# A change to a kernel

A Trainium2 kernel in raw Bass. Each change is traced through the code before it is run; then its result is given, and at the end why.

## The inputs

From the reference program:

~~~python
kernel_name = 'mk_gnn_resnorm_d1_gnn_r8_4e3f2a'
~~~

The reference program's inputs, by name, type and shape:

~~~text
x: float32 [1250, 768]
src: int32 [20000]
dst: int32 [20000]
L0_gnn_W1: float32 [768, 2048]
L0_gnn_att_src1: float32 [4, 512]
L0_gnn_att_dst1: float32 [4, 512]
L0_gnn_b1: float32 [2048]
L0_gnn_W2: float32 [2048, 768]
L0_gnn_att_src2: float32 [1, 768]
L0_gnn_att_dst2: float32 [1, 768]
L0_gnn_b2: float32 [768]
~~~

## The kernel

This version passes the check below. Parts that the changes do not touch are left out, as marked.

~~~python
from contextlib import ExitStack
import concourse.bass as bass
from concourse import mybir
F32 = mybir.dt.float32
F32R = mybir.dt.float32r
BF16 = mybir.dt.bfloat16
U16 = mybir.dt.uint16
I32 = mybir.dt.int32
ALU = mybir.AluOpType
ACT = mybir.ActivationFunctionType
AX = mybir.AxisListType
RMAX = bass.bass_isa.ReduceOp.max
N = 1250
E = 20000
B = 125
NB = N // B
PAIRS = E // (2 * B)
D = 768
H = 4
HC = 512
KD = D // 128
HID = H * HC
KC = HID // 128
KH = KC // 2
W2E = 6
WR = 6
DH = D // 2
SLOPE = 0.2
UP = 1 / SLOPE - 1
EPS = 1e-5
MASKED = -1.0e30
BANK = 512
BB = 4
CW = BB * B
TCH = [(0, BB), (BB, 2 * BB), (2 * BB, NB)]
SLOTS = E // B
G = 7
GF = 3
HB = 8
PADS = SLOTS + G - 1
XA0 = 576
STEPS = -(-SLOTS // G)
WD = (42, 42, 41)
WS = (0, 42, 84)
NW = 3 * NB
WM = 10 * 42
LG = 8
LV, LA = 18, 2
WQ = 4
PACK = 256
TR = 3
WRING = 3
XL = 2
XP = 112
XW = 11
FS = 8
FU = 16
FE = FU - FS
CT = 8
WSPL = 26
WROW = 21
XR = 3
GT = NB // 2
GN = GT * B
NG = 2 * H
CHUNKS = NG * NB
PR = 3
ER = 2
MR = 3
SPLIT = (260, 258, 256, 254, 252)
ONES = 2
# ... lines 72 to 74 left out
QP = 3
QW = 2 * B
RP = ((0, 112), (112, B))
RS = 16 * len(RP)
CUT = ((256, 512), (254, 512), (254, 508), (250, 510), (252, 504))
PLACE = (((0, 0), (0, 1), (1, 0)), ((1, 1), (2, 0), (3, 0)), ((2, 1), (3, 1), (4, 0)), ((4, 1), (5, 0), (6, 0)),
# ... lines 81 to 87 left out
def in_bank(t):
    return HC + ONES - SPLIT[t]
def win_cols(w):
    return NB * WD[w % 3]
def folds(w):
    return range(FS, FS + 2) if w == 0 else range(FS + 1 + w, min(FS + 2 + w, FU + 1))
def win_base(w):
    return B * (w // 3) + WS[w % 3]
def gat_kernel(nc, x, src, dst, W1, as1, ad1, b1, W2, as2, ad2, b2, out):
    xT_d = nc.dram_tensor("xT_scratch", (NB, 128, 2, KD * B), F32, kind="Internal").ap()
    rows_d = nc.dram_tensor("rows_scratch", (2 * H, N), F32, kind="Internal").ap()
    g_d = nc.dram_tensor("shift_scratch", (H, NB, B), F32, kind="Internal").ap()
    nb_d = nc.dram_tensor("mask_scratch", (NB, B, N), BF16, kind="Internal").ap()
    s2_d = nc.dram_tensor("score2_scratch", (NB, B), F32, kind="Internal").ap()
    hid_d = nc.dram_tensor("hidden_scratch", (N, HID), F32, kind="Internal").ap()
    with ExitStack() as ctx:
        def sem(name):
            return ctx.enter_context(nc.semaphore(name))
        cursor = [((nc.sbuf_base + 31) // 32) * 32]
        top = [cursor[0]]
        def sb(name, shape, dt):
            size = 1
            cursor[0] = (cursor[0] + 31) // 32 * 32
            for s in shape[1:]:
                size *= s
            size *= {F32: 4, F32R: 4, I32: 4, BF16: 2, U16: 2}[dt]
            t = nc.alloc_sbuf_tensor_at(name, shape, dt, offset=cursor[0])
            cursor[0] += ((size + 31) // 32) * 32
            top[0] = max(top[0], cursor[0])
            return t
        C = sb("counts", [B, NB, N], U16)
# ... lines 119 to 223 left out
        cursor[0] = base0
        W2p = sb("W2p", [128, KC, 2, D], F32R)
        cursor[0] = xr_at
        w2raw = sb("w2raw", [128, 6, D], F32)
# ... lines 228 to 275 left out
        PS = ctx.enter_context(nc.psum_tensor("ps", [128, 8, BANK], F32))
# ... lines 277 to 373 left out
        hid_done = sem("hid_done")
        w2_hi = sem("w2_hi")
        w2_lo_p = sem("w2_lo_p")
        w2_lo = sem("w2_lo")
        ht_ps = sem("ht_ps")
# ... lines 379 to 396 left out
        def count_bank(s, c):
            return PS[0:B, 2 + 3 * s + c, 0:(TCH[c][1] - TCH[c][0]) * B]
        def make_bank(j):
            return PS[0:B, 6 + j % 2, :]
        def acc_big(t):
            return PS[0:B, t, 0:in_bank(t)]
        def acc_small(t):
            lo = 0 if t == 0 else in_bank(t - 1)
            return PS[0:B, GT if t == 0 else t - 1, lo:lo + SPLIT[t]]
# ... lines 406 to 420 left out
        def ag_at(c):
            q, b = c // NB, c % NB
            return (NB + GT - 1) * q + (b + 1 if b < NB - 1 else NB + GT - 1)
        def ag_block(q, t):
            return (NB + GT - 1) * q + NB + t
        def ag2_at(c):
            return c + 1 if c < NB - 1 else NB + GT - 1
        def all_stored(eng, j):
            eng.wait_ge(hid_stored[j % GT], RS * (NG - 1 + j // GT))
        def win_bank(w):
            return PS[0:B, w % WRING, 0:win_cols(w)]
        block = ctx.enter_context(nc.Block())
        def w2_raw(c):
            if c in (13, 15):
                return w2late[:, c // 2 - 6, :]
            return w2raw[:, {12: 1, 14: 0}.get(c, c % 6), :]
        def w2_lo_done(eng, c):
            if c < W2F:
                eng.wait_ge(w2_lo_p, c + 1)
            else:
                eng.wait_ge(w2_lo, c - W2F + 1)
        def h2_banks(s):
            return PS[0:B, 2 * s:2 * s + 2, 0:DH]
        def ht_banks(half):
            return ((6, 7), (4, 5))[half]
        def ht_part(half, part, a):
            return hT[half][:, part, a * KH // 2:(a + 1) * KH // 2, :].rearrange("p k n -> p (k n)")
# ... lines 448 to 460 left out
        def at_slot(first, i, v):
            return nc.s_assert_within(first + G * i + v, 0, PADS - 1,
                                      skip_runtime_bounds_check_because="a window's steps end with the padding")
        def chunk_of(c):
            return c // NB // 2, c // NB % 2, c % NB
        def pslot(c):
            return pbuf[:, c % PR, :] if c < CHUNKS else pbuf2[:, c % PR, :]
        def hi_slot(c):
            return PThi[:, c % PR, :] if c < CHUNKS else PT2[(c - CHUNKS) % PR2][:, 0, :]
        def lo_slot(c):
            return PTlo[:, c % PR, :] if c < CHUNKS else PT2[(c - CHUNKS) % PR2][:, 1, :]
        def act_relu(act, c):
            h, g, b = chunk_of(c)
            if c >= PR:
                act.wait_ge(pt_lo, c - PR + 1)
            src, bias = (drow, s_up[:, h, b:b + 1]) if h < H else (drow2, s2_up[:, b:b + 1])
            if h < H and b == 0:
                act.wait_ge(ld_drow[g], RS * (h + 1))
            act.activation(pslot(c), src[:, g * GN:(g + 1) * GN], ACT.Relu, scale=UP, bias=bias).then_inc(z_done, 1)
        def pool_add(pool, c):
            h, g, b = chunk_of(c)
            pool.wait_ge(z_done, c + 1)
            if h == 0:
                pool.wait_ge(gbc_sb, 1)
            elif h < H and b == 0:
                pool.wait_ge(ld_grow[g], RS * h)
            elif h == H:
                pool.wait_ge(g2_sb, 1)
                if g == 1:
                    pool.wait_ge(g2_sb, 2)
            src = grow if h < H else grow2
            pool.tensor_tensor(pslot(c), pslot(c), src[:, g * GN:(g + 1) * GN], ALU.add).then_inc(e_done, 1)
        def act_exp(act, c):
            h, g, b = chunk_of(c)
            act.wait_ge(e_done, c + 1)
            bias = s_sl[:, h, b:b + 1] if h < H else s2_sl[:, b:b + 1]
            act.activation(pslot(c), pslot(c), ACT.Exp, scale=SLOPE, bias=bias).then_inc(p_done, 1)
        def dve_counts(dve, c):
            h, g, b = chunk_of(c)
            dve.wait_ge(p_done, c + 1)
            dve.scalar_tensor_tensor(pslot(c), pslot(c), 1.0, C[:, b, g * GN:(g + 1) * GN], ALU.min, ALU.mult).then_inc(pc_done, 1)
        def act_hi(act, c):
            act.wait_ge(pc_done, c + 1)
            if PR <= c < CHUNKS:
                act.wait_ge(ag, ag_at(c - PR))
            if c >= CHUNKS + PR2:
                act.wait_ge(ag2, ag2_at(c - CHUNKS - PR2))
            act.activation(hi_slot(c), pslot(c), ACT.Copy).then_inc(pt_hi, 1)
        def dve_lo(dve, c):
            dve.wait_ge(pt_hi, c + 1)
            dve.tensor_tensor(lo_slot(c), pslot(c), hi_slot(c).bitcast(F32), ALU.subtract).then_inc(pt_lo, 1)
        def dve_shift(dve, h, dcol):
            lo, hi = h * NB, (h + 1) * NB
            dve.wait_ge(mx_done if h < H else mx_all, hi if h < H else QP)
            dve.scalar_tensor_tensor(mneg[:, lo:hi], mx[:, lo:hi], -1.0, dcol, ALU.mult, ALU.subtract).then_inc(m_neg, 1)
            dve.wait_ge(m_neg, h + 1)
            dve.scalar_tensor_tensor(negm[:, lo:hi], mneg[:, lo:hi], SLOPE, mneg[:, lo:hi], ALU.mult, ALU.min).then_inc(m_sb, 1)
            dve.wait_ge(m_sb, h + 1)
            dve.scalar_tensor_tensor(gcol[:, lo:hi], negm[:, lo:hi], 1 / SLOPE, dcol, ALU.mult, ALU.add).then_inc(g_done, 1)
        @block.sync
        def _(sp):
# ... lines 522 to 533 left out
            def load_w1(h):
                sp.dma_start(w1raw[:], W1[:, h * HC:(h + 1) * HC].rearrange("(k p) c -> p k c", p=128)
                             ).then_inc(ld_w1, 16)
            def store_nb(b):
                sp.wait_ge(nbs_done, b + 1)
                for lo, hi in RP:
                    sp.dma_start(nb_d[b, lo:hi, :], nbs[b % 2][lo:hi, :]).then_inc(nb_stored[b % 2], 16)
# ... lines 541 to 549 left out
            def load_nb(h, b):
                i = NB * h + b
                if i >= MR:
                    sp.wait_ge(mx_done, i - MR + 1)
                if h == 0:
                    sp.wait_ge(nb_stored[b % 2], RS * (b // 2 + 1) if b != 2 else RS * NB // 2)
                if i == 2:
                    sp.wait_ge(nb_stored[1], RS * NB // 2)
                for lo, hi in RP:
                    sp.dma_start(nbm[lo:hi, i % MR, :], nb_d[b, lo:hi, :]).then_inc(ld_nb[i % MR], 16)
            def spread_row(row, count):
                return row.rearrange("(o n) -> o n", o=1).broadcast_to([count, row.shape[0]])
            def load_drow(h, g):
                if h > 0:
                    sp.wait_ge(z_done, 2 * NB * (h - 1) + NB * (g + 1))
                for lo, hi in RP:
                    sp.dma_start(drow[lo:hi, g * GN:(g + 1) * GN], spread_row(rows_d[H + h, g * GN:(g + 1) * GN], hi - lo)
                                 ).then_inc(ld_drow[g], 16)
            def load_grow(h, g):
                sp.wait_ge(e_done, 2 * NB * (h - 1) + NB * (g + 1))
                for lo, hi in RP:
                    sp.dma_start(grow[lo:hi, g * GN:(g + 1) * GN],
                                 spread_row(g_d[h].rearrange("b p -> (b p)")[g * GN:(g + 1) * GN], hi - lo)).then_inc(ld_grow[g], 16)
            def store_shift(h):
                sp.wait_ge(g_done, h + 1)
                for lo, hi in RP:
                    sp.dma_start(g_d[h].rearrange("b p -> p b")[lo:hi, :], gcol[lo:hi, h * NB:(h + 1) * NB],
                                 allow_slow_non_contiguous=True).then_inc(g_stored, 16)
                sp.wait_ge(g_stored, RS * h)
            def load_srow(h):
                if h > 0:
                    sp.wait_ge(mx_done, NB * h)
                for lo, hi in RP:
                    sp.dma_start(srow[lo:hi, :], spread_row(rows_d[h], hi - lo)).then_inc(ld_srow, 16)
            def load_xr(h, j):
                u = NB * (h - 1) + j
                if u >= XR:
                    sp.wait_ge(mk_done, NB + u - XR + 1)
                sp.dma_start(xr[:, u % XR, :, :].bitcast(F32), xT_d[j]).then_inc(ld_xr[u % XR], 16)
            def store_hid(n):
                h, j = n // NB, n % NB
                sp.wait_ge(hid_done, n + 1)
                for lo, hi in RP:
                    sp.dma_start(hid_d[j * B + lo:j * B + hi, h * HC:(h + 1) * HC], vbuf[lo:hi, n % GT, :]).then_inc(hid_stored[n % GT], 16)
            def load_w2(c):
                if 6 <= c < 12:
                    sp.wait_ge(w2_lo_p, c - 5)
                sp.dma_start(w2_raw(c), W2[128 * c:128 * c + 128, :]).then_inc(ld_w2[c % W2F], 16)
            def load_hb(b):
                all_stored(sp, b)
                if b >= 2:
                    sp.wait_ge(ht_ps, 2 * b - 2)
                for lo, hi in RP:
                    sp.dma_start(hblk[lo:hi, b % 2, :], hid_d[b * B + lo:b * B + hi, :]).then_inc(ld_hb[b % 2], 16)
# ... lines 604 to 658 left out
            for t in range(GT):
                store_hid(NB * (H - 1) + t)
                if 1 <= t < 3:
                    load_hb(t - 1)
            sp.wait_ge(w2_lo_p, 7)
            load_w2(14)
            sp.wait_ge(w2_lo_p, 8)
            load_w2(12)
            sp.wait_ge(v_done, H * NB)
# ... lines 668 to 675 left out
            def load_nb2(b):
                if b >= M2:
                    sp.wait_ge(mx_done, H * NB + b - M2 + 1)
                for lo, hi in RP:
                    sp.dma_start(nbm2[b % M2][lo:hi, :], nb_d[b, lo:hi, 0:N4]).then_inc(ld_nb2[b % M2], 16)
            def load_part(p):
                for lo, hi in RP:
                    sp.dma_start(nbp[p][lo:hi, :, :], nb_d[:, lo:hi, N4 + p * QW:N4 + (p + 1) * QW].rearrange("b p n -> p b n")
                                 ).then_inc(ld_nbp[p], 16)
            def store_s2(b):
                sp.wait_ge(al2_done, 2 * b + 1)
                for lo, hi in RP:
                    sp.dma_start(s2_d[b, lo:hi].rearrange("(p o) -> p o", o=1), al2[lo:hi, 0, b:b + 1], allow_slow_non_contiguous=True
                                 ).then_inc(s2_stored, 16)
            def load_s2(b):
                sp.wait_ge(s2_stored, RS * (b + 1))
                for lo, hi in RP:
                    sp.dma_start(arow2[lo:hi, b * B:(b + 1) * B], spread_row(s2_d[b], hi - lo)).then_inc(ld_s2[max(0, b // 2 - 1)], 16)
# ... lines 694 to 707 left out
                load_s2(b)
                if b == 4:
                    for i in range(M2, 2 * M2):
                        load_nb2(i)
                if b == 5:
                    for i in range(2 * M2, NB):
                        load_nb2(i)
            def load_xres(n):
                if n >= GT:
                    sp.wait_ge(y_b, n - GT + 1)
                for lo, hi in RP:
                    sp.dma_start(xres[n % GT][lo:hi, :], x[n * B + lo:n * B + hi, :]).then_inc(ld_xres[n % GT], 16)
            def store_out(n):
                if n < NB - 1:
                    sp.wait_ge(y_done, n + 1)
                    for lo, hi in RP:
                        sp.dma_start(out[n * B + lo:n * B + hi, :], y[lo:hi, n, :]).then_inc(out_stored, 16)
                else:
                    for a in range(2):
                        sp.wait_ge(y_done, n + 1 + a)
                        for lo, hi in RP:
                            sp.dma_start(out[n * B + lo:n * B + hi, a * DH:(a + 1) * DH], y[lo:hi, n, a * DH:(a + 1) * DH]
                                         ).then_inc(out_stored, 16)
            sp.wait_ge(al2_done, 2 * NB)
            sp.wait_ge(h2_ps, 2 * NB)
            for lo, hi in RP:
                sp.dma_start(b2row[lo:hi, :], spread_row(b2, hi - lo)).then_inc(ld_b2, 16)
            sp.wait_ge(g_done, H + 1)
            for n in range(NB):
                load_xres(n)
            for n in range(NB):
                store_out(n)
            sp.wait_ge(out_stored, RS * (NB + 1))
        @block.gpsimd
        def _(pool):
            pool.memset(ident[:], 0.0).then_inc(consts, 1)
            pool.iota(colid[:], [[1, N]], base=0, channel_multiplier=0).then_inc(consts, 1)
            pool.memset(zero[:], 0.0)
            pool.memset(one[:], 1.0).then_inc(consts, 1)
            pool.iota(wtab[:], [[B, NB + 1], [WD[0], 3]], base=0, channel_multiplier=0,
                      allow_small_or_imprecise_dtypes=True).then_inc(consts, 1)
            pool.iota(slotid[:, 0, :], [[1, 2]], base=1, channel_multiplier=2,
                      allow_small_or_imprecise_dtypes=True).then_inc(consts, 1)
            pool.iota(slotid[:, 1, :], [[-1, 2]], base=SLOTS, channel_multiplier=-2,
                      allow_small_or_imprecise_dtypes=True).then_inc(consts, 1)
            pool.wait_ge(consts, 6)
            pool.affine_select(out=ident[:], in_=ident[:], compare_op=ALU.not_equal, fill=1.0, base=0,
                               pattern=[[-1, 128]], channel_multiplier=1).then_inc(consts, 1)
            pool.iota(tab0[:], [[N, NB], [1, WD[0]]], base=0, channel_multiplier=0).then_inc(consts, 1)
            pool.memset(acz[:], 0.0).then_inc(consts, 1)
            def split_w1(h, k):
                pool.wait_ge(w1_hi, KD * h + k + 1)
                pool.tensor_tensor(W1lo[:, bass.ds(k, 1), :], w1raw[:, bass.ds(k, 1), :],
                                   W1hi[:, bass.ds(k, 1), :].bitcast(F32), ALU.subtract).then_inc(w1_lo, 1)
            def split_w2(c):
                pool.wait_ge(w2_hi, c + 1)
                pool.tensor_tensor(W2p[:, c, 1, :], w2_raw(c), W2p[:, c, 0, :].bitcast(F32), ALU.subtract
                                   ).then_inc(w2_lo_p, 1)
            for k in range(KD):
                split_w1(0, k)
            pool_add(pool, 0)
            pool_add(pool, 1)
            for c in range(CHUNKS):
                h, g, b = chunk_of(c)
                if c + 2 < CHUNKS:
                    pool_add(pool, c + 2)
                if g == 0 and 3 <= b < 3 + KD:
                    if h + 1 == H:
                        split_w2(b - 3)
                if h == H - 1 and g == 1 and b in (6, 8):
                    split_w2(b // 2 + 3)
            def pow_var(n):
                pool.wait_ge(y_var, n + 1)
                pool.tensor_tensor(rstd[:, n:n + 1], vpe[:, n:n + 1], mhalf[:], ALU.pow).then_inc(y_pow, 1)
            def add_bias(n):
                pool.wait_ge(ld_xres[n % GT], RS * (n // GT + 1))
                pool.tensor_tensor(xres[n % GT][:], xres[n % GT][:], b2row[:], ALU.add).then_inc(xb_done, 1)
            def add_bias_late(n):
                pool.wait_ge(y_b, n + 1)
                pool.tensor_tensor(y[:, n, :], y[:, n, :], b2row[:], ALU.add).then_inc(yb_done, 1)
            for c in range(CHUNKS, CHUNKS + 2 * NB):
                pool_add(pool, c)
            pool.wait_ge(ld_b2, RS)
            add_bias_late(0)
            add_bias_late(1)
            pow_var(0)
            add_bias(5)
            pow_var(1)
            add_bias_late(2)
            add_bias_late(3)
            pow_var(2)
            add_bias(6)
            pow_var(3)
            add_bias_late(4)
            pow_var(4)
            add_bias(7)
            pow_var(5)
            add_bias(8)
            pow_var(6)
            add_bias(9)
            for n in range(7, NB):
                pow_var(n)
        @block.scalar
        def _(act):
            def split_xT(j):
                act.wait_ge(xt_ps, j + 1)
                act.activation(xa[:, 0, 0:4, j, :], PS[:, 6, 0:4 * B].rearrange("p (k n) -> p k n", k=4), ACT.Copy)
                act.activation(xa[:, 0, 4:KD, j, :], PS[:, 7, 0:2 * B].rearrange("p (k n) -> p k n", k=2), ACT.Copy
                               ).then_inc(xt_hi, 1)
            def split_w1(k, h=0):
                act.activation(W1hi[:, k, :], w1raw[:, k, :], ACT.Copy).then_inc(w1_hi, 1)
            def split_h(u):
                act.wait_ge(mk_done, u + 1)
                act.activation(hx[:, u % NB, 0:HC], make_bank(u), ACT.Copy).then_inc(h_hi, 1)
            def slot_ones(g):
                lo = (LV + g) * LG
                for v in range(LG):
                    sq = act.activation(oh_lo[:, lo + v, :], colid[:, 0:B], ACT.Square, scale=-1.0, bias=elo[:, lo + v:lo + v + 1])
                sq.then_inc(lo_sq, 1)
                act.wait_ge(lo_sq, g + 1)
                act.activation(oh_lo[:, lo:lo + LG, :], oh_lo[:, lo:lo + LG, :], ACT.Relu, scale=-1.0, bias=one[:]).then_inc(lo_made, 1)
            def shift_table(w):
                if w >= TR:
                    act.wait_ge(win_done, w - TR + 1)
                act.activation(table[:, w % TR, 0:win_cols(w)].rearrange("p (c n) -> p c n", c=NB), tab0[:, :, 0:WD[w % 3]], ACT.Copy,
                               bias=float(win_base(w))).then_inc(tab_done, 1)
            def strip_out(w):
                act.wait_ge(win_done, w + 1)
                act.activation(C[:, :, win_base(w):win_base(w) + WD[w % 3]], win_bank(w).rearrange("p (c n) -> p c n", c=NB), ACT.Copy
                               ).then_inc(strip_done, 1)
            def mask_out(b):
                act.wait_ge(ct_ps, b + 1)
                if b >= 2:
                    act.wait_ge(nb_stored[b % 2], RS * (b // 2))
                act.activation(nbs[b % 2][:, 0:2 * CW].rearrange("p (a n) -> p a n", a=2), PS[0:B, 3:5, 0:CW], ACT.Copy,
                               scale=-MASKED, bias=MASKED)
                act.activation(nbs[b % 2][:, 2 * CW:N], PS[0:B, 5, 0:2 * B], ACT.Copy, scale=-MASKED, bias=MASKED).then_inc(nbs_done, 1)
            def attention_columns():
                act.wait_ge(ecol_ps, 1)
                act.wait_ge(consts, 9)
                for h in range(H):
                    for v in range(2):
                        lo = (v * H + h) * 4
                        last = act.activation(acz[:, 4 * h:4 * h + 4, v * H + h], PS[:, 0, lo:lo + 4], ACT.Copy)
                last.then_inc(acz_done, 1)
            def weights_out(u):
                act.wait_ge(wt_ps, u + 1)
                act.activation(wT[:, u % 2, :].rearrange("p (a k) -> p a k", a=2), PS[:, 3:5, 0:DH], ACT.Copy).then_inc(wt_sb, 1)
            def folded_rows_out():
                act.wait_ge(wrow_ps, 1)
                act.activation(warow[:, 0:DH], PS[0:2 * H, 5, 0:DH], ACT.Copy)
                act.activation(warow[:, DH:D], PS[0:2 * H, 7, 0:DH], ACT.Copy).then_inc(wrow_sb, 1)
            def score_rows_out(c):
                act.wait_ge(rows_ps, c + 1)
                act.activation(rows[:, TCH[c][0] * B:TCH[c][1] * B],
                               PS[0:2 * H, 6 + c % 2, 0:(TCH[c][1] - TCH[c][0]) * B], ACT.Copy).then_inc(rows_sb, 1)
# ... lines 864 to 872 left out
            for w in range(NW):
# ... lines 874 to 883 left out
                if w == FE + 1:
                    act.wait_ge(wcol_ps, 1)
                    act.activation(wahi[:], PS[:, 7, 0:2 * H * KD].rearrange("p (k v) -> p k v", k=KD), ACT.Copy).then_inc(wa_hi, 1)
                if w >= CT and (w - CT) % 3 == 0:
                    mask_out((w - CT) // 3)
                if WROW < w <= WROW + 3:
                    score_rows_out(w - WROW - 1)
                if WSPL <= w < WSPL + 3:
                    if w == WSPL:
                        act.wait_ge(ld_w1, 16)
                    split_w1(2 * (w - WSPL))
                    split_w1(2 * (w - WSPL) + 1)
                if w == WROW + 4:
                    act.wait_ge(al_ps, 1)
# ... lines 898 to 920 left out
            def elu(n):
                act.wait_ge(v_done, n + 1)
                if n >= ER:
                    act.wait_ge(hid_done, n - ER + 1)
                act.activation(ebuf[:, n % ER, :], vbuf[:, n % GT, :], ACT.Relu, scale=-1.0).then_inc(neg_done, 1)
                act.wait_ge(neg_done, n + 1)
                act.activation(ebuf[:, n % ER, :], ebuf[:, n % ER, :], ACT.Exp, scale=-1.0).then_inc(ex_done, 1)
            def split_hT(n):
                act.wait_ge(ht_ps, n + 1)
                if n >= 2:
                    act.wait_ge(h2_ps, n - 1)
                for a, bank in enumerate(ht_banks(n % 2)):
                    hi = act.activation(ht_part(n % 2, 0, a), PS[:, bank, 0:4 * B], ACT.Copy)
                hi.then_inc(ht_hi, 1)
            def split_w2(c):
                act.wait_ge(ld_w2[c % W2F], 16 * (c // W2F + 1))
                act.activation(W2p[:, c, 0, :], w2_raw(c), ACT.Copy).then_inc(w2_hi, 1)
            for c in range(CHUNKS):
                h, g, b = chunk_of(c)
                if c > 0:
# ... lines 941 to 943 left out
                    if c + 2 < CHUNKS:
                        act_relu(act, c + 2)
                if g == 0 and 3 <= b < 3 + KD:
                    if h + 1 < H:
                        if b == 3:
                            act.wait_ge(ld_w1, 16 * (h + 2))
                            act.wait_ge(mk_done, NB * (h + 1))
                        split_w1(b - 3, h + 1)
                    else:
                        if b == 3:
                            act.wait_ge(mk_done, NB * H)
                        split_w2(b - 3)
                if h == H - 1 and g == 1 and b in (6, 8):
                    act.wait_ge(ag, ag_at(c - 3))
                    split_w2(b // 2 + 3)
                if 2 <= b < 2 + GT and c >= NB:
                    elu(GT * (c // NB - 1) + b - 2)
                if g == 1 and h + 1 < H and b >= 3:
                    split_h(NB * (h + 1) + b - 3)
                if g == 0 and b < 3 and h > 0:
                    split_h(NB * h + NB - 3 + b)
            def h2_out(b):
                act.wait_ge(h2_ps, 2 * b + 2)
                act.activation(h2f[:, b, :].rearrange("p (a n) -> p a n", a=2), h2_banks(b % 2), ACT.Copy).then_inc(h2_sb, 1)
            split_hT(0)
            act.wait_ge(ag, ag_at(CHUNKS - 1))
            split_w2(8)
            split_w2(9)
            elu(H * NB - GT)
            elu(H * NB - GT + 1)
            split_w2(10)
            split_w2(11)
            for n in range(2, GT):
                elu(H * NB - GT + n)
# ... lines 978 to 980 left out
            for c in range(12, KC):
                if c == KC - 1:
                    act.wait_ge(w2_lo, c - W2F)
                split_w2(c)
            def row2_out(to, banks):
                lo, mid, hi = banks
                act.activation(to[:, 0:CW], PS[0:B, lo, 0:CW], ACT.Copy)
                act.activation(to[:, CW:2 * CW], PS[0:B, mid, 0:CW], ACT.Copy)
                return act.activation(to[:, 2 * CW:N], PS[0:B, hi, 0:2 * B], ACT.Copy)
            def shift2_out(g):
                act.wait_ge(bc2_ps, 3 + g)
                act.activation(grow2[:, g * GN:g * GN + CW], PS[0:B, 4 + 2 * g, 0:CW], ACT.Copy)
                act.activation(grow2[:, g * GN + CW:(g + 1) * GN], PS[0:B, 5 + 2 * g, 0:B], ACT.Copy).then_inc(g2_sb, 1)
# ... lines 994 to 1000 left out
            def split_h2(b):
                act.activation(h2x[:, b, 0:D], h2f[:, b, :], ACT.Copy).then_inc(h2_hi, 1)
# ... lines 1003 to 1028 left out
        def _(dve):
# ... lines 1030 to 1042 left out
            def per_window(ap):
                return ap.rearrange("p (u o) -> p u o", o=1).broadcast_to([PAIRS, 2, NW])
            def per_slot(ap):
                return ap.rearrange("p (o w) -> p o w", o=1).broadcast_to([PAIRS, 2, NW])
# ... lines 1047 to 1065 left out
            dve.wait_ge(ecol_sb, 2)
            dve.tensor_scalar(hi_e, hi_e, -1.5 * 2.0 ** 23, None, ALU.add).then_inc(ecol_sb, 1)
            dve.wait_ge(ecol_sb, 3)
            dve.scalar_tensor_tensor(elo[:, 0:SLOTS].rearrange("p (n u) -> p n u", u=2), hi_e, -float(B), src_e, ALU.mult, ALU.add
                                     ).then_inc(ekeys, 1)
            dve.scalar_tensor_tensor(ekey[:, 0:SLOTS].rearrange("p (n u) -> p n u", u=2), hi_e, float(N), dst_e, ALU.mult, ALU.add
                                     ).then_inc(ekeys, 1)
            dve.wait_ge(consts, 7)
            dve.tensor_copy(ident_b[:], ident[:]).then_inc(consts_v, 1)
            dve.wait_ge(keys_ps, 1)
            dve.tensor_reduce(kred[:], PS[0:2 * NW, 6, 0:PAIRS], AX.X, ALU.max).then_inc(keys_red, 1)
            def plan_row():
                dve.wait_ge(keys_row, 1)
                dve.wait_ge(consts_v, 5)
                last, rv = PS[0:1, 6, 2 * PAIRS:2 * PAIRS + NW], PS[0:1, 6, 2 * PAIRS + NW:2 * PAIRS + 2 * NW]
                dve.tensor_scalar(row[:, 0, :], rv, -1.0, float(SLOTS), ALU.mult, ALU.add).then_inc(plan, 1)
                dve.wait_ge(plan, 7)
                dve.tensor_tensor(row[:, 1, :], last, row[:, 0, :], ALU.subtract)
                dve.tensor_scalar(rng_f[:, 0, 0:NW], row[:, 0, :], float(SLOTS - 1), None, ALU.min).then_inc(plan, 1)
                dve.wait_ge(plan, 8)
                dve.tensor_scalar(row[:, 1, :], row[:, 1, :], 1.0, 1.0 / G, ALU.max, ALU.mult).then_inc(plan, 1)
                dve.wait_ge(plan, 9)
                dve.tensor_scalar(row[:, 1, :], row[:, 1, :], (G - 1) / (2 * G), 1.5 * 2.0 ** 23, ALU.add, ALU.add).then_inc(plan, 1)
                dve.wait_ge(plan, 10)
                dve.tensor_scalar(rng_f[:, 1, 0:NW], row[:, 1, :], -1.5 * 2.0 ** 23, None, ALU.add).then_inc(plan, 1)
                dve.wait_ge(plan, 11)
                dve.tensor_tensor_scan(row[:, 2, :], ones1[:], rng_f[:, 1, 0:NW], 0.0, ALU.mult, ALU.add).then_inc(plan, 1)
                dve.wait_ge(plan, 12)
                dve.tensor_tensor(rng_f[:, 2, 0:NW], row[:, 2, :], rng_f[:, 1, 0:NW], ALU.subtract).then_inc(plan, 1)
                dve.scalar_tensor_tensor(rng_f[:, 3, 0:NW], rng_f[:, 1, 0:NW], float(PACK), rng_f[:, 0, 0:NW], ALU.mult, ALU.add
                                         ).then_inc(plan, 1)
                dve.wait_ge(plan, 13)
                dve.tensor_copy(rng_i[:, :, WQ - 1:WQ], rng_f[:, 2, :].rearrange("p (q w) -> p q w", w=WQ)[:, :, 0:1])
                dve.wait_ge(plan, 14)
                dve.tensor_copy(rng_i[:, :, WQ:2 * WQ], rng_f[:, 3, :].rearrange("p (q w) -> p q w", w=WQ)).then_inc(ranges, 1)
            dve.wait_ge(ekeys, 2)
            for g in range(LV):
                dve.tensor_tensor(oh_lo[:, g * LG:(g + 1) * LG, :], colid[:, 0:B].rearrange("p (o n) -> p o n", o=1).broadcast_to([B, LG, B]),
                                  elo[:, g * LG:(g + 1) * LG].rearrange("p (s o) -> p s o", o=1).broadcast_to([B, LG, B]),
                                  ALU.is_equal).then_inc(lo_v, 1)
                if g == 0:
                    plan_row()
            def split_xT(j):
                dve.wait_ge(xt_hi, j + 1)
                dve.tensor_tensor(xa[:, 1, 0:4, j, :], PS[:, 6, 0:4 * B].rearrange("p (k n) -> p k n", k=4),
                                  xa[:, 0, 0:4, j, :].bitcast(F32), ALU.subtract)
                dve.tensor_tensor(xa[:, 1, 4:KD, j, :], PS[:, 7, 0:2 * B].rearrange("p (k n) -> p k n", k=2),
                                  xa[:, 0, 4:KD, j, :].bitcast(F32), ALU.subtract).then_inc(xt_lo, 1)
            def split_h(u):
                dve.wait_ge(h_hi, u + 1)
                dve.tensor_tensor(hlo[:, u % NB, :], make_bank(u), hx[:, u % NB, 0:HC].bitcast(F32), ALU.subtract).then_inc(h_lo, 1)
            def split_w1(h, k):
                dve.wait_ge(w1_hi, KD * h + k + 1)
                dve.tensor_tensor(W1lo[:, k, :], w1raw[:, k, :], W1hi[:, k, :].bitcast(F32), ALU.subtract).then_inc(w1_lo, 1)
            def strip_of(b):
                dve.wait_ge(strip_done, 3 * b + 3)
                if b >= 1:
                    dve.wait_ge(ct_ps, b)
                dve.tensor_scalar(strip[:], C[:, :, b * B:(b + 1) * B], 1.0, None, ALU.min).then_inc(strip16, 1)
            def one_hots(w, first, count, before):
                dve.wait_ge(tab_done, w + 1)
                if w >= 2:
                    dve.wait_ge(win_done, w - 1)
                with dve.Fori(0, count) as i:
                    later = (i + 31) // 32
                    dve.wait_ge(oh_free, before * later + i + 1)
                    for v in range(G):
                        oh = dve.tensor_scalar(ring[:, w % 2, v, 0:win_cols(w)], table[:, w % TR, 0:win_cols(w)],
                                               ekey[:, bass.ds(at_slot(first, i, v), 1)], None, ALU.is_equal)
                        if v in (GF - 1, G - 1):
                            oh.then_inc(oh_done, 1)
            dve.wait_ge(ranges, 1)
            for w in range(NW):
                if w % WQ == 0:
                    plans = windows_plan(mybir.EngineType.DVE, w // WQ)
                one_hots(w, *plans[w % WQ])
                if XW <= w < XW + NB:
                    split_xT(w - XW)
                if w >= CT - 2 and (w - CT + 2) % 3 == 0:
                    strip_of((w - CT + 2) // 3)
                if w == FE + 2:
                    dve.wait_ge(wa_hi, 1)
                    dve.tensor_tensor(walo[:], PS[:, 7, 0:2 * H * KD].rearrange("p (k v) -> p k v", k=KD), wahi[:].bitcast(F32), ALU.subtract
                                      ).then_inc(wa_lo, 1)
            def maxima(h, b):
                i = NB * h + b
                dve.wait_ge(ld_nb[i % MR], RS * (i // MR + 1))
                if b == 0:
                    dve.wait_ge(ld_srow, RS * (h + 1))
                if i >= 1:
                    dve.wait_ge(mx_done, i)
                dve.memset(gate[:], 0.0)
                dve.tensor_tensor_reduce(out=junk[:], in0=nbm[:, i % MR, :], in1=srow[:], scale=1.0, scalar=-3.0e38,
                                         op0=ALU.add, op1=ALU.max, accum_out=mx[:, i:i + 1]).then_inc(mx_done, 1)
            strip_of(NB - 2)
            for j in range(NB - 1):
                split_h(j)
                if j == 0:
                    strip_of(NB - 1)
                if j in (1, 2):
                    maxima(0, j - 1)
                if 3 <= j < 7:
                    maxima(0, 2 * j - 4)
                    maxima(0, 2 * j - 3)
                if j == 6:
                    dve.wait_ge(al_sb, 1)
                    dve_shift(dve, 0, al[:, H, :])
            dve_counts(dve, 0)
            dve_lo(dve, 0)
            split_h(NB - 1)
            dve_counts(dve, 1)
            def denominators(q, part):
                lo, hi = ((0, 2), (2, GT))[part]
                n = GT * q
                dve.wait_ge(ag, ag_block(q, hi - 1))
                first = lo * BANK + in_bank(lo) - 1
                step = BANK + in_bank(1) - in_bank(0)
                sums = PS[0:B, :, :].rearrange("p k n -> p (k n)")[:, first:first + (hi - lo - 1) * step + 1:step]
                dve.tensor_scalar(deps[:, n + lo:n + hi], sums, 1e-16, None, ALU.add).then_inc(d_eps, 1)
                dve.wait_ge(d_eps, 2 * q + part + 1)
                dve.reciprocal(rden[:, n + lo:n + hi], deps[:, n + lo:n + hi]).then_inc(d_done, 1)
                dve.wait_ge(d_done, 2 * q + part + 1)
            def evict(q, t):
                h, n = q // 2, GT * q + t
                if q > 0:
                    dve.wait_ge(hid_stored[t], RS * q)
                if n == 0:
                    dve.wait_ge(ld_b1, RS)
                s = SPLIT[t]
                dve.scalar_tensor_tensor(vbuf[:, t, 0:s], acc_small(t), rden[:, n:n + 1], b1row[:, h * HC:h * HC + s], ALU.mult, ALU.add)
                dve.scalar_tensor_tensor(vbuf[:, t, s:HC], acc_big(t)[:, 0:HC - s], rden[:, n:n + 1], b1row[:, h * HC + s:(h + 1) * HC],
                                         ALU.mult, ALU.add).then_inc(v_done, 1)
            def elu(n):
                dve.wait_ge(ex_done, n + 1)
                dve.scalar_tensor_tensor(vbuf[:, n % GT, :], ebuf[:, n % ER, :], -1.0, vbuf[:, n % GT, :], ALU.add, ALU.max
                                         ).then_inc(hid_done, 1)
            def split_hT(n):
                dve.wait_ge(ht_hi, n + 1)
                for a, bank in enumerate(ht_banks(n % 2)):
                    lo = dve.tensor_tensor(ht_part(n % 2, 1, a), PS[:, bank, 0:4 * B], ht_part(n % 2, 0, a).bitcast(F32),
                                           ALU.subtract)
                lo.then_inc(ht_lo, 1)
            def evict_group(q):
                denominators(q, 0)
                evict(q, 0)
                evict(q, 1)
                denominators(q, 1)
                for t in range(2, GT):
                    evict(q, t)
            for c in range(CHUNKS):
                h, g, b = chunk_of(c)
                if c > 0:
                    dve_lo(dve, c)
                    if c + 1 < CHUNKS:
                        dve_counts(dve, c + 1)
                if g == 0 and b < 3 and h > 0:
                    split_h(NB * h + NB - 3 + b)
                if b == 0 and c >= NB:
                    evict_group(c // NB - 1)
                if 3 <= b < 3 + GT and c >= NB:
                    elu(GT * (c // NB - 1) + b - 3)
                if g == 0 and 4 <= b < 4 + KD and h + 1 < H:
                    split_w1(h + 1, b - 4)
                if h + 1 < H:
                    if g == 1 and 3 <= b < 3 + GT:
                        maxima(h + 1, 2 * (b - 3))
                        maxima(h + 1, 2 * (b - 3) + 1)
                    if (g, b) == (1, 2 + GT):
                        dve_shift(dve, h + 1, al[:, H + h + 1, :])
                if g == 1 and h + 1 < H and b >= 3:
                    split_h(NB * (h + 1) + b - 3)
            def lo_w2(c):
                dve.wait_ge(w2_hi, c + 1)
                dve.tensor_tensor(W2p[:, c, 1, :], w2_raw(c), W2p[:, c, 0, :].bitcast(F32), ALU.subtract).then_inc(w2_lo, 1)
            split_hT(0)
            evict_group(NG - 1)
            lo_w2(8)
            lo_w2(9)
            elu(H * NB - GT)
            elu(H * NB - GT + 1)
            lo_w2(10)
            lo_w2(11)
            for n in range(2, GT):
                elu(H * NB - GT + n)
            split_hT(1)
            split_hT(2)
            for c in range(12, KC):
                lo_w2(c)
            dve.wait_ge(ld_a2, 2 * RS)
            def scores2(b):
                dve.wait_ge(h2_sb, b + 1)
                if b > 0:
                    dve.wait_ge(al2_done, 2 * b)
                for v in range(2):
                    dve.scalar_tensor_tensor(a2junk[:, v, :], h2f[:, b, :], 1.0, a2row[:, v, :], ALU.mult, ALU.mult,
                                             accum_out=al2[:, v, b:b + 1]).then_inc(al2_done, 1)
            def maxima2(b):
                i = H * NB + b
                dve.wait_ge(ld_nb2[b % M2], RS * (b // M2 + 1))
                if b == 0:
                    dve.wait_ge(ld_s2[0], 4 * RS)
                dve.wait_ge(mx_done, i)
                dve.memset(gate[:], 0.0)
                dve.tensor_tensor_reduce(out=junk2[:], in0=nbm2[b % M2][:], in1=arow2[:, 0:N4], scale=1.0,
                                         scalar=-3.0e38, op0=ALU.add, op1=ALU.max, accum_out=mx[:, i:i + 1]).then_inc(mx_done, 1)
            def part_maxima2(p, b):
                i = p * NB + b
                if b == 0:
                    dve.wait_ge(ld_nbp[p], RS)
                    dve.wait_ge(ld_s2[p + 1], 2 * RS if p < QP - 1 else RS)
                    if p == 0:
                        dve.wait_ge(mx_done, (H + 1) * NB)
                    if p == QP - 1:
                        dve.wait_ge(bc2_sb, 1)
                if i > 0:
                    dve.wait_ge(mx_last, i)
                dve.memset(gate[:], 0.0)
                dve.tensor_tensor_reduce(out=junk2[:, 0:QW], in0=nbp[p][:, b, :], in1=arow2[:, N4 + p * QW:N4 + (p + 1) * QW], scale=1.0,
                                         scalar=-3.0e38, op0=ALU.add, op1=ALU.max, accum_out=mxp[:, i:i + 1]).then_inc(mx_last, 1)
            def merge(p):
                lo, hi = H * NB, (H + 1) * NB
                dve.wait_ge(mx_last, (p + 1) * NB)
                if p > 0:
                    dve.wait_ge(mx_all, p)
                dve.tensor_tensor(mx[:, lo:hi], mx[:, lo:hi], mxp[:, p * NB:(p + 1) * NB], ALU.max).then_inc(mx_all, 1)
            for b in range(NB):
                if b > 0 and b + 1 < NB:
                    split_hT(2 * b + 2)
                if b in (5, 6):
# ... lines 1295 to 1312 left out
            def split_h2(b):
                dve.wait_ge(h2_hi, b + 1)
                dve.tensor_tensor(h2lo[:, b, :], h2f[:, b, :], h2x[:, b, 0:D].bitcast(F32), ALU.subtract).then_inc(h2_lo, 1)
            for b in range(NB):
                part_maxima2(2, b)
            merge(2)
            dve_shift(dve, H, al2[:, 1, :])
            def evict2(n):
# ... lines 1321 to 1333 left out
                for j, (ps, lo, hi) in enumerate(reversed(parts) if n == NB - 1 else parts):
                    hi = min(hi, D)
                    if n == NB - 1 and j == 1:
                        dve.wait_ge(ag2, NB + GT + GT)
                    v = dve.scalar_tensor_tensor(y[:, n, lo:hi], ps[:, 0:hi - lo], rden[:, i:i + 1], xres[t][:, lo:hi], ALU.mult, ALU.add)
# ... lines 1339 to 1346 left out
            def norm(n):
# ... lines 1348 to 1359 left out
                for a in range(1 if n < NB - 1 else 2):
                    lo, hi = (0, D) if n < NB - 1 else (a * DH, (a + 1) * DH)
                    dve.tensor_scalar(y[:, n, lo:hi], y[:, n, lo:hi], mv[:, n, 0:1], rstd[:, n:n + 1], ALU.subtract, ALU.mult).then_inc(y_done, 1)
            split_h2(0)
            dve_counts(dve, CHUNKS)
# ... lines 1365 to 1391 left out
        def _(pe):
# ... lines 1393 to 1427 left out
            def transpose_x(j):
                if j % XL == 0:
                    pe.wait_ge(ld_x[j // XL], 32)
                if j >= 1:
                    pe.wait_ge(xt_lo, j)
                for k in range(KD):
                    t = pe.transpose(PS[:, 6 + k // 4, (k % 4) * B:(k % 4 + 1) * B],
                                     xall[:, j, k * 128:(k + 1) * 128],
                                     ident[0:B, 0:B])
                t.then_inc(xt_ps, 1)
            def products(dst, parts, start, stop, shared=False):
                (ahi, alo), (bhi, blo) = parts
                n = blo.shape[1]
                pe.matmul(dst, ahi, bhi, start=start, stop=False, skip_group_check=shared)
                pe.matmul(dst[:, 0:n], ahi, blo, start=False, stop=False, skip_group_check=shared)
                return pe.matmul(dst, alo, bhi, start=False, stop=stop, skip_group_check=shared)
# ... lines 1444 to 1473 left out
            def transpose_counts(b):
                pe.wait_ge(strip16, b + 1)
                if b >= 1:
                    pe.wait_ge(nbs_done, b)
                for c in range(NB):
                    t = pe.matmul(PS[0:B, 3 + c // BB, (c % BB) * B:(c % BB + 1) * B], strip[:, c, :], ident_b[0:B, 0:B],
                                  start=True, stop=True)
                t.then_inc(ct_ps, 1)
            def score_rows(c):
                lo, hi = TCH[c]
                if c == 0:
                    pe.wait_ge(xt_lo, NB)
                if c == 2:
                    pe.wait_ge(rows_sb, 1)
                for k in range(KD):
                    t = products(PS[0:2 * H, 6 + c % 2, 0:(hi - lo) * B],
                                 ((wahi[:, k, :], walo[:, k, :]), (xa[:, 0, k, lo:hi, :].rearrange("p b n -> p (b n)"),
                                   xa[:, 1, k, lo:hi, :].rearrange("p b n -> p (b n)"))),
                                 k == 0, k == KD - 1)
                t.then_inc(rows_ps, 1)
            def spread(col, place, lo=0, hi=NB):
                for b in range(lo, hi):
                    bank, at = place(b)
                    t = pe.matmul(PS[0:B, bank, at:at + B], col(b).broadcast_to([B, B]), ident[0:B, 0:B], start=True, stop=True)
                return t
            def four_from(bank):
                return lambda b: (bank + b // BB, b % BB * B)
# ... lines 1501 to 1505 left out
            for w in range(NW):
# ... lines 1507 to 1509 left out
                if w == FE:
# ... lines 1511 to 1513 left out
                    t.then_inc(wcol_ps, 1)
                if w >= CT and (w - CT) % 3 == 0:
                    transpose_counts((w - CT) // 3)
                for i in folds(w):
# ... lines 1518 to 1542 left out
            def transpose_h(n):
                b, half = n // 2, n % 2
                if half == 0:
                    pe.wait_ge(ld_hb[b % 2], RS * (b // 2 + 1))
                if n >= 2:
                    pe.wait_ge(ht_lo, n - 1)
                for k in range(KH):
                    t = pe.transpose(PS[:, ht_banks(half)[k // 4], (k % 4) * B:(k % 4 + 1) * B],
                                     hblk[:, b % 2, (half * KH + k) * 128:(half * KH + k + 1) * 128], ident[0:B, 0:B])
                t.then_inc(ht_ps, 1)
            def chunk(c):
# ... lines 1554 to 1558 left out
                def piece(t, small):
                    s = SPLIT[t]
                    p = (PThi[:, c % PR, t * B:(t + 1) * B], PTlo[:, c % PR, t * B:(t + 1) * B])
                    if small:
                        return products(acc_small(t), (p, (hx[:, b, 0:s], hlo[:, b, 0:s])), b == 0, b == NB - 1, True)
                    return products(acc_big(t), (p, (hx[:, b, s:HC + ONES], hlo[:, b, s:HC])), b == 0 and t == GT - 1, b == NB - 1, True)
                for t in range(-1, GT):
                    if t + 1 < GT:
                        if b == 0 and q > 0:
                            pe.wait_ge(v_done, GT * (q - 1) + t + 2)
                        piece(t + 1, True)
# ... lines 1570 to 1573 left out
            def make(h, b):
                u = NB * (h - 1) + b
                if b == 0:
                    pe.wait_ge(w1_lo, KD * (h + 1))
                pe.wait_ge(h_lo, NB * h + b - 1)
                pe.wait_ge(ld_xr[u % XR], 16 * (u // XR + 1))
                for k in range(KD):
                    t = products(make_bank(b),
                                 ((xr[:, u % XR, 0, k * B:(k + 1) * B], xr[:, u % XR, 1, k * B:(k + 1) * B]),
                                  (W1hi[:, k, :], W1lo[:, k, :])), k == 0, k == KD - 1)
                t.then_inc(mk_done, 1)
            for c in range(CHUNKS):
                h, g, b = chunk_of(c)
                chunk(c)
                if g == 1 and h + 1 < H:
                    make(h + 1, b)
                if c == CHUNKS - 3:
                    transpose_h(0)
            def mm_half(n):
                b, half = n // 2, n % 2
                pe.wait_ge(ht_lo, n + 1)
                for k in range(KH):
# ... lines 1596 to 1598 left out
                    for a in range(2):
                        t = products(h2_banks(b % 2)[:, a, :],
                                     ((hT[half][:, 0, k, :], hT[half][:, 1, k, :]),
                                      (W2p[:, c, 0, a * DH:(a + 1) * DH], W2p[:, c, 1, a * DH:(a + 1) * DH])),
                                     c == 0, c == KC - 1)
                t.then_inc(h2_ps, 1)
# ... lines 1605 to 1630 left out
            def piece2(c, t, i, first):
                g, b = c // NB, c % NB
                p2 = PT2[c % PR2]
                p = (p2[:, 0, t * B:(t + 1) * B], p2[:, 1, t * B:(t + 1) * B])
                ps, lo, hi = acc2(g, t)[i]
                return products(ps, (p, (h2x[:, b, lo:hi], h2lo[:, b, lo:min(hi, D)])), b == 0 and first, b == NB - 1, True)
            for c in range(NB):
                pe.wait_ge(pt_lo, CHUNKS + c + 1)
# ... lines 1639 to 1658 left out
_INS = ["x", "src", "dst", "L0_gnn_W1", "L0_gnn_att_src1", "L0_gnn_att_dst1", "L0_gnn_b1",
        "L0_gnn_W2", "L0_gnn_att_src2", "L0_gnn_att_dst2", "L0_gnn_b2"]
def kernel(**inputs):
# ... lines 1662 to 1667 left out
    for name in _INS:
        a = _np.ascontiguousarray(inputs[name])
        arrays[f"in_{name}"] = a
        args.append(nc.dram_tensor(f"in_{name}", a.shape, _mybir.dt.from_np(a.dtype), kind="ExternalInput").ap())
    args.append(nc.dram_tensor("out_0", (N, D), F32, kind="ExternalOutput").ap())
# ... lines 1673 to 1676 left out
~~~

## The check

Each version is built for the chip and then run in the instruction-level simulator with its race detector on. The run must end, and the outputs must be finite and agree with the reference within bounds. A version can fail by a data race, a semaphore race, a deadlock, NaN or inf, wrong values, a read of memory that it has not written, or a refusal by the build. The simulator fills memory that was never written with NaN and refuses most reads of bytes that still belong to an earlier tile. The race detector takes semaphore waits and drains, with what follows from them, as order. Queue order serves between TensorE's matmuls and transposes, except in the row-tile case below; on another engine it does not order a compute instruction's write after an earlier compute instruction's read, whatever the distance. It also counts as data races, when nothing orders them, two engines on one PSUM bank and 32-partition quadrant, reads included; two matmuls from different row tiles of one tiling mode into one bank and quadrant; and two Pool instructions in which different Q7 cores both read or both write the same 16 partitions, the cores being counted from each operand's start partition. A wait on an engine's compute instruction covers its earlier compute instructions. Most reads of SBUF or PSUM bytes last written under another tensor's name are refused, padding included.

## Change 1, to the kernel above

~~~diff
--- before.py
+++ after.py
@@ -759,23 +759,12 @@
                 pool.wait_ge(w1_hi, KD * h + k + 1)
                 pool.tensor_tensor(W1lo[:, bass.ds(k, 1), :], w1raw[:, bass.ds(k, 1), :],
                                    W1hi[:, bass.ds(k, 1), :].bitcast(F32), ALU.subtract).then_inc(w1_lo, 1)
-            def split_w2(c):
-                pool.wait_ge(w2_hi, c + 1)
-                pool.tensor_tensor(W2p[:, c, 1, :], w2_raw(c), W2p[:, c, 0, :].bitcast(F32), ALU.subtract
-                                   ).then_inc(w2_lo_p, 1)
-            for k in range(KD):
-                split_w1(0, k)
             pool_add(pool, 0)
             pool_add(pool, 1)
             for c in range(CHUNKS):
                 h, g, b = chunk_of(c)
                 if c + 2 < CHUNKS:
                     pool_add(pool, c + 2)
-                if g == 0 and 3 <= b < 3 + KD:
-                    if h + 1 == H:
-                        split_w2(b - 3)
-                if h == H - 1 and g == 1 and b in (6, 8):
-                    split_w2(b // 2 + 3)
             def pow_var(n):
                 pool.wait_ge(y_var, n + 1)
                 pool.tensor_tensor(rstd[:, n:n + 1], vpe[:, n:n + 1], mhalf[:], ALU.pow).then_inc(y_pow, 1)
@@ -1117,6 +1106,9 @@
             def split_w1(h, k):
                 dve.wait_ge(w1_hi, KD * h + k + 1)
                 dve.tensor_tensor(W1lo[:, k, :], w1raw[:, k, :], W1hi[:, k, :].bitcast(F32), ALU.subtract).then_inc(w1_lo, 1)
+            def split_w2(c):
+                dve.wait_ge(w2_hi, c + 1)
+                dve.tensor_tensor(W2p[:, c, 1, :], w2_raw(c), W2p[:, c, 0, :].bitcast(F32), ALU.subtract).then_inc(w2_lo_p, 1)
             def strip_of(b):
                 dve.wait_ge(strip_done, 3 * b + 3)
                 if b >= 1:
@@ -1226,6 +1218,10 @@
                     elu(GT * (c // NB - 1) + b - 3)
                 if g == 0 and 4 <= b < 4 + KD and h + 1 < H:
                     split_w1(h + 1, b - 4)
+                if h == H - 1 and g == 0 and 4 <= b < 4 + KD:
+                    split_w2(b - 4)
+                if h == H - 1 and g == 1 and b in (7, 9):
+                    split_w2(b // 2 + 3)
                 if h + 1 < H:
                     if g == 1 and 3 <= b < 3 + GT:
                         maxima(h + 1, 2 * (b - 3))
~~~

### Trace

**Step 1: the diff, hunk by hunk.**
- Hunk 1 (Pool): removes `split_w2(c)`, which wrote `W2p[:, c, 1, :]` and incremented `w2_lo_p`.
- Hunk 1, next lines: removes `for k in range(KD): split_w1(0, k)`, which wrote `W1lo` for head 0 and incremented `w1_lo`. The Pool definition of `split_w1` stays.
- Hunk 1, chunk loop: removes the calls for c = 0..5 (last head, g = 0, b = 3..8) and c = 6, 7 (g = 1, b = 6, 8).
- Hunk 2 (Vector): adds `split_w2(c)`, with the same operands and the same semaphores `w2_hi` and `w2_lo_p`.
- Hunk 3 (Vector chunk loop): adds calls for h = 3, g = 0, b = 4..9 with index b - 4, and for g = 1, b in (7, 9) with index `b // 2 + 3`.

**Step 2: indices of the moved W2 work.** For g = 0, b = 4..9 gives indices 0..5. For g = 1, b = 7 gives 7 // 2 + 3 = 6 and b = 9 gives 4 + 3 = 7. That is 0..7 in order, eight increments of `w2_lo_p`, the same as Pool made. The later `lo_w2` begins at 8 and uses `w2_lo`. The numbering is intact.

**Step 3: can the new Vector waits close a cycle?** With NB = 10, h = 3, g = 0, b = 4 is c = 64. Vector waits `w2_hi >= 1`. ScalarE produces it in `split_w2(b - 3)` at b = 3, c = 63, after `act.wait_ge(mk_done, NB * H)`, that is 40. The last `make(3, 9)` is issued by TensorE at c = 59, so that wait needs nothing from Vector's chunk 64. At the end of the group, c = 69, Vector asks `w2_hi >= 6`, which ScalarE issues at b = 8, c = 68.

For index 6, Vector waits at c = 77 for `w2_hi >= 7`. ScalarE issues it at c = 76 after `ag_at(73)`, and its load waits `w2_lo_p >= 1`, reached at c = 64. Index 7 is taken at c = 79, and ScalarE's part is at c = 78 after `ag_at(75)`. Each producer is one chunk earlier, so no cycle is visible here.

**Step 4: legality and order of the moved subtraction.** Its operands are `w2_raw(c)`, `W2p[:, c, 0, :]` and `W2p[:, c, 1, :]`, all in SBUF, on 128 partitions starting at partition 0. The form equals `lo_w2`, which Vector already runs. Raw slots are reloaded only after `sp.wait_ge(w2_lo_p, c - 5)`, so for c = 6 the wait of 1 covers the read of slot 0. Both of Vector's inputs start in quadrant 0, so the Trainium skill's page on the Vector engine gives no hang for this instruction. The W2 half of the move closes on those lines.

**Step 5: who now writes `W1lo` for head 0?** The removed Pool loop made `split_w1(0, 0..5)`. The remaining Pool body calls only `pool_add`, `pow_var` and the bias adds, so Pool's `split_w1` is now defined and never called. Vector's `split_w1(h, k)` is called from one printed place: `if g == 0 and 4 <= b < 4 + KD and h + 1 < H: split_w1(h + 1, b - 4)`. Its smallest first argument is 1. Vector's window loop and the `for j in range(NB - 1)` prologue contain no call. ScalarE's `split_w1(2 * (w - WSPL))` writes `W1hi` and increments `w1_hi`, not `w1_lo`.

**Step 6: does the original count rely on those six?** `make(h, b)` says `if b == 0: pe.wait_ge(w1_lo, KD * (h + 1))`. For h = 1 this is 12. In the passing version Pool gave 6 and Vector's pass for head 1 at c = 4..9 gave 6, exactly 12. For h = 2 it is 18 and for h = 3 it is 24, again exact with 6 + 18. An unseen producer of six more would make these waits pass before the current head's `W1lo` was written, so the constants match these two producers only. The new total over the whole kernel is 18.

**Step 7: run the new counts.** TensorE reaches `make(1, 0)` just after `chunk(10)` (h = 0, g = 1, b = 0). It waits for `w1_lo >= 12`. By c = 9 Vector can have given at most 6. Its next six come at c = 24..29.

Can Vector reach c = 24 while TensorE stands still? At c = 24 `dve_lo` waits `pt_hi >= 25`. ScalarE's `act_hi` for c >= 3 waits `ag >= ag_at(c - PR)`. For c = 14 that is `ag_at(11)`, which needs TensorE's chunk 11, and that chunk lies behind `make(1, 0)`. Vector therefore stops at c = 14 at the latest. The wait for 12 can never be met, on any schedule.

**Step 8: is there an earlier stop, or a read of unwritten bytes first?** Head 0's product block `h_block` is left out, so its own wait on `W1lo` is not shown. If it waits `w1_lo >= 6`, nothing gives the first increment. Vector's head-1 splits need `w1_hi >= 7`, which ScalarE gives only after `act.wait_ge(mk_done, NB * (h + 1))`, that is all ten head-0 blocks. In that case the stop is already at head 0, with `split_h(0)` on Vector and ScalarE held behind `mk_done`.

The alternative is that head 0 reads `W1lo` with no wait tied to `w1_lo`. In the passing version TensorE's read had to be ordered after Pool's writes. The next printed Pool signals, `e_done` from `pool_add`, feed the attention chunks, for which Vector's `dve_counts(dve, 0)` comes after `split_h(0..8)`. So `w1_lo` is the natural signal, and a read of never-written `W1lo` is the smaller possibility.

**Step 9: remaining place.** With its first work removed, Pool meets `pool_add(0)`, which waits `z_done >= 1` and `gbc_sb >= 1`. These waits protect its inputs as before, so no new unordered access appears from the earlier start.

**Step 10: weighing.** The W2 move itself is sound, its riskiest access being Vector's read of `W2p[:, c, 0, :]`, closed by `dve.wait_ge(w2_hi, c + 1)`. The loss of head 0's six `w1_lo` increments is certain to stop TensorE, at the latest at `make(1, 0)`, and probably already at head 0's first product. A read of unwritten `W1lo` ranks second, since it depends on a wait that is not shown. The forecast is a deadlock.

Verdict before the run: it deadlocks (chance of passing: 2 in 100).

### Result

The version deadlocked.

~~~text
DeadlockException: Deadlock detected!
simulate(): machine quiescent with 7 timeline(s) still parked — deadlock:
  Core 0: DVE waits for ACT, ACT waits for PE, PE waits for DVE.
  The program has branches, so an instruction said to be still to come may never run.
  Core 0: DVE is stuck at I-5254 (TensorTensor, kernel.py:1105): h_hi (Sem181) is 0 and must be >= 1. ACT I-1441 (Activation, kernel.py:810) would add 1, but ACT is stuck at it; 39 more instructions would add to it.
  Core 0: ACT is stuck at I-1441 (Activation, kernel.py:810): mk_done (Sem183) is 0 and must be >= 1. PE I-10093 (Matmult, kernel.py:1439) would add 1, but comes 18 instructions after I-10075, where PE is stuck; 39 more instructions would add to it.
  Core 0: PE is stuck at I-10075 (EventSemaphore, just before kernel.py:1437): w1_lo (Sem180) is 0 and must be >= 6. DVE I-5346 (TensorTensor, kernel.py:1108) would add 1, but comes 67 instructions after I-5254, where DVE is stuck; 17 more instructions would add to it.
  Core 0: PL is stuck at I-877 (EventSemaphore, just before kernel.py:492): z_done (Sem222) is 0 and must be >= 1. ACT I-1466 (Activation, kernel.py:479) would add 1, but comes 15 instructions after I-1441, where ACT is stuck; 99 more instructions would add to it.
  Core 0: SP is stuck at I-265 (DMACopy, kernel.py:540): nbs_done (Sem186) is 8 and must be >= 9. ACT I-1445 (Activation, kernel.py:833) would add 1, but comes 3 instructions after I-1441, where ACT is stuck; 1 more instruction would add to it.
~~~

## Trying a fix

Steps 5 to 8 name the fault. PE holds `w1_lo` at 0, needing 6; ACT's `mk_done` and DVE's `h_hi` follow. DVE's 1 plus 17 increments are step 6's 18. The deleted Pool loop must return; on Pool it needs nothing from blocked DVE.

~~~diff
--- before.py
+++ after.py
@@ -760,4 +760,6 @@
                 pool.tensor_tensor(W1lo[:, bass.ds(k, 1), :], w1raw[:, bass.ds(k, 1), :],
                                    W1hi[:, bass.ds(k, 1), :].bitcast(F32), ALU.subtract).then_inc(w1_lo, 1)
+            for k in range(KD):
+                split_w1(0, k)
             pool_add(pool, 0)
             pool_add(pool, 1)
~~~

Pool again gives the first six `w1_lo` increments, so waits for 6, 12, 18 and 24 match their producers. No count or space is added. The hidden risk is the W2 move: Vector's wait at c = 64 follows ScalarE's c = 63, and the eight `w2_lo_p` increments keep their order. An overlay or load order in left-out lines could still break it, but the `w2_hi` wait that Pool used is kept, which makes a pass likely. Chance of passing: 92 in 100.

The patched version passed the check.

The run confirms that head 0's six `w1_lo` increments were what was missing, and that the W2 split passes on Vector, so the left-out lines that the forecast feared do no harm in this check; the patched version was not run on a chip. The patch cures the fault: the low halves are computed again. It gives up one part of the change, the deletion of Pool's two-line loop. No other place needs mending for this check.

## Why change 1 failed

The rule comes from the code: a wait must have enough increments that do not depend on passing it. Before the change Pool's `for k in range(KD): split_w1(0, k)` met it, since Pool waits there for `w1_hi` and for nothing that TensorE does after its wait for `w1_lo >= 6`.

A chip would hang too (not run): the Trainium skill's page on debugging hangs names unsatisfiable semaphore waits as a cause.

The trace in hindsight. Step 5 decided it: no caller with head 0 remains. Step 8 then described the stop at head 0 that the message reports. Its `w1_lo >= 6` was conditional because `h_block` is left out; the result settles it, and with it the doubt about reading unwritten `W1lo`. Step 7's block at `make(1, 0)` was not reached in this run.

Step 4 is false where it says "Raw slots are reloaded only after `sp.wait_ge(w2_lo_p, c - 5)`". That holds for c = 6 to 11; chunks 14 and 12 reuse slots 0 and 1 after `w2_lo_p` 7 and 8, which cover the reads by splits 6 and 7. The patched version settles that the W2 move itself passes.

To carry over. When a change moves or deletes instructions that increment a semaphore, check for each wait on that semaphore that enough of the increments that are left do not depend on passing that wait.
